# A change to a kernel

A Trainium2 kernel in raw Bass. Each change is traced through the code before it is run; then its result is given, and at the end why.

## The inputs

From the reference program:

~~~python
kernel_name = 'mk_macaron_d2_jaxref_r8_9ea596'
~~~

The reference program's inputs, by name, type and shape:

~~~text
L0_attn_x: float32 [32, 256, 128]
L0_attn_w_qkv: float32 [384, 128]
L0_attn_w_proj: float32 [128, 128]
L0_attn_b_proj: float32 [128]
L0_ffn_W_r: float32 [128, 128]
L0_ffn_W_k: float32 [128, 128]
L0_ffn_W_v: float32 [128, 128]
L0_ffn_mu_r: float32 [128]
L0_ffn_mu_k: float32 [128]
L1_attn_W_qkv: float32 [128, 3072]
L1_attn_b_qkv: float32 [3072]
L1_attn_W_out: float32 [1024, 128]
L1_attn_b_out: float32 [128]
L1_ffn_weight: float32 [128, 128]
L1_ffn_alpha: float32 [1]
L1_ffn_bias: float32 [128]
~~~

## The kernel

This version passes the check below. Parts that the changes do not touch are left out, as marked.

~~~python
from contextlib import ExitStack
import numpy as np
import concourse.bass as bass
from concourse import mybir
F32 = mybir.dt.float32
F32R = mybir.dt.float32r
ALU = mybir.AluOpType
ACT = mybir.ActivationFunctionType
AX_X = mybir.AxisListType.X
P = 128
NB, S, C = 32, 256, 128
J = S // P
H, D = 16, 64
PAIRS = H // 2
G = 2
HG = H // G
PG = PAIRS // G
VW = 96
ATTN0_SCALE = float(1.0 / np.sqrt(8.0).astype(np.float32))
EPS = 1e-5
LOAD = 4
class Step:
    def __init__(self, half, parity):
        self.half, self.parity = half, parity
    def back(self, lag):
        n = self.parity - lag
        return Step(self.half + (n - n % 2) // 2, n % 2)
    @property
    def n(self):
        return self.half * 2 + self.parity
    def within(self, count):
        return not isinstance(self.half, int) or 0 <= self.n < count
def run_steps(eng, count, lag, step):
    for t in range(lag):
        step(Step(t // 2, t % 2))
    with eng.Fori(lag // 2, count // 2) as half:
        step(Step(half, 0))
        step(Step(half, 1))
    for t in range(count, count + lag):
        step(Step(t // 2, t % 2))
def wait(eng, sem, value):
    if isinstance(value, int) and value <= 0:
        return
    eng.wait_ge(sem, value)
def macaron_kernel(nc, x_in, w_qkv0, w_proj0, b_proj0, W_r, W_k, W_v, mu_r, mu_k,
                   W_qkv1, b_qkv1, W_out1, b_out1, w_tern, alpha, bias_tern, pos_t, x_out):
    ctx = ExitStack()
    with ctx:
        def sb(name, shape, dt=F32):
            return ctx.enter_context(nc.sbuf_tensor(name, shape, dt))
        def sem(name):
            return ctx.enter_context(nc.semaphore(name))
# ... lines 53 to 61 left out
        WQ, WK, WV, WP, FR, FK, FV, TW = range(8)
# ... lines 63 to 73 left out
        banks = [ctx.enter_context(nc.psum_tensor(f"bank{i}", [P, 512], F32)) for i in range(8)]
        def halves(b, w=C):
            return banks[b][:, 0:J * w].rearrange("p (j c) -> p j c", j=J)
        block_entry = sem("consts_ready")
        loaded = [sem(f"x_loaded{i}") for i in range(NB // LOAD)]
        stored = sem("x_stored")
        w_loaded = sem("w_loaded")
        bias_loaded = sem("bias_loaded")
        ident_zeroed = sem("ident_zeroed")
        wT_ready = sem("wT_ready")
        w_ready = sem("w_ready")
        chain = sem("dve_chain")
        ln_var = sem("ln_var")
        ln_std = sem("ln_std")
        ln_ready = sem("ln_ready")
        tern_sum = sem("tern_sum")
        xin_v = x_in.rearrange("b (p j) c -> p b (j c)", j=J)
        xout_v = x_out.rearrange("b (p j) c -> p b (j c)", j=J)
# ... lines 92 to 94 left out
        def chained(dve, ins):
            chain_count[0] += 1
            ins.then_inc(chain, 1)
            dve.wait_ge(chain, chain_count[0])
        def setup_sync(sp):
            def load_x(b):
                sp.dma_start(x_flat[:, b:b + LOAD, :], xin_v[:, b:b + LOAD, :]).then_inc(loaded[b // LOAD], 16)
# ... lines 102 to 115 left out
        N_WDMA = 1 + 5 + 2 + 1
        N_BDMA = 3 * J
        def setup_pool(pool):
            pool.memset(ident[:, :], 0.0).then_inc(ident_zeroed, 1)
            pool.wait_ge(ident_zeroed, 1)
            pool.affine_select(out=ident[:, :], in_=ident[:, :], compare_op=ALU.not_equal, fill=1.0, base=0,
                               pattern=[[-1, P]], channel_multiplier=1).then_inc(block_entry, 1)
            pool.memset(xT[:, :, 0:1], 0.0).then_inc(block_entry, 1)
            pool.memset(ones[:, :], 1.0).then_inc(block_entry, 1)
        def setup_pe(pe):
            pe.wait_ge(w_loaded, 16 * N_WDMA)
            pe.wait_ge(block_entry, 3)
            for k in range(8):
                mm = pe.transpose(banks[k // 4][:, (k % 4) * P:(k % 4 + 1) * P], w_raw[:, k, :], ident[:, :])
            mm.then_inc(wT_ready, 1)
            pe.wait_ge(tern_sum, 1)
            pe.matmul(banks[2][:, 0:1], ones[:, :], tern[:, 0:1], start=True, stop=True).then_inc(tern_sum, 1)
        def setup_dve(dve):
            def stats_of(seqs):
                for b in seqs:
                    if b % LOAD == 0:
                        dve.wait_ge(loaded[b // LOAD], 16)
                    for j in range(J):
                        dve.bn_stats(stats[:, b * J + j, :], x[:, b, j, :]).then_inc(chain, 1)
                        chain_count[0] += 1
# ... lines 141 to 166 left out
        N_WREADY = 7
# ... lines 168 to 191 left out
        def layer_consts_act(act, k):
            act.wait_ge(ln_var, k + 1)
            act.activation(rstd[:, :], lnt[:, 0, :], ACT.Sqrt).then_inc(ln_std, 1)
        def normalise(eng, out, n):
            for j in range(J):
                at = n * J + j
                ins = eng.tensor_scalar(out[:, j, :], x_chunks[:, bass.ds(at, 1), :].rearrange("p o c -> p (o c)"),
                                        rstd[:, bass.ds(at, 1)], nbias[:, bass.ds(at, 1)], ALU.mult, ALU.add)
            return ins
        def add_stats(dve, n, sems):
            for j in range(J):
                at = n * J + j
                dve.bn_stats(stats[:, bass.ds(at, 1), :].rearrange("p o s -> p (o s)"),
                             x_chunks[:, bass.ds(at, 1), :].rearrange("p o c -> p (o c)")).then_inc(sems, 1)
        def seq(n):
            return x[:, bass.ds(n, 1), :, :].rearrange("p o j c -> p (o j) c")
        def ffn_layer(layer):
            names = "xn_ready t_ready xT_ready k_ready r_ready relu_ready gate_ready kact_ready kv_ready gated updated stats".split()
            q = {n: sem(f"f{layer}_{n}") for n in names}
            LAG = 6
            T_BANK, K_BANK, R_BANK, KV_BANK = (0, 1), (2, 3), (4, 5), (6, 7)
            PROJECT, VALUE, GATE, UPDATE = 1, 2, 3, 4
            def pool(eng):
                pass
            def pe(eng):
                if layer == 0:
                    eng.wait_ge(w_ready, N_WREADY)
                def step(t):
                    k = t.back(PROJECT)
                    if k.within(NB):
                        s = k.parity
                        eng.wait_ge(q["xT_ready"], k.n + 1)
                        wait(eng, q["relu_ready"], k.n - 1)
                        eng.matmul(banks[K_BANK[s]][:, 0:S], wk_now[:, :], xT[:, s, 1:1 + S], start=True, stop=False)
                        eng.matmul(banks[K_BANK[s]][:, 0:S], wk_prev[:, :], xT[:, s, 0:S], start=False,
                                   stop=True).then_inc(q["k_ready"], 1)
                    v = t.back(VALUE)
                    if v.within(NB):
                        s = v.parity
                        eng.wait_ge(q["kact_ready"], v.n + 1)
                        wait(eng, q["gated"], v.n - 1)
                        for j in range(J):
                            mm = eng.matmul(halves(KV_BANK[s])[:, j, :], kact[:, s, j::J], wT[:, FV, :],
                                            start=True, stop=True)
                        mm.then_inc(q["kv_ready"], 1)
                    if t.within(NB):
                        eng.wait_ge(q["xn_ready"], t.n + 1)
                        wait(eng, q["xT_ready"], t.n - 1)
                        for j in range(J):
                            mm = eng.transpose(halves(T_BANK[t.parity])[:, j, :], xn[:, t.parity, j, :], ident[:, :])
                        mm.then_inc(q["t_ready"], 1)
                    if k.within(NB):
                        s = k.parity
                        wait(eng, q["gate_ready"], k.n - 1)
                        for j in range(J):
                            eng.matmul(halves(R_BANK[s])[:, j, :], xT[:, s, 1 + j::J], wr_now[:, :],
                                       start=True, stop=False)
                            mm = eng.matmul(halves(R_BANK[s])[:, j, :], xT[:, s, j:S:J], wr_prev[:, :],
                                            start=False, stop=True)
                        mm.then_inc(q["r_ready"], 1)
                run_steps(eng, NB, LAG, step)
            def act(eng):
                layer_consts_act(eng, layer)
                def step(t):
                    if t.within(NB):
                        s = t.parity
                        eng.wait_ge(q["t_ready"], t.n + 1)
                        wait(eng, q["r_ready"], t.n - 1)
                        eng.copy(xT[:, s, 1:1 + S].rearrange("c (p j) -> c j p", j=J),
                                 halves(T_BANK[s])).then_inc(q["xT_ready"], 1)
                    k = t.back(PROJECT)
                    if k.within(NB):
                        s = k.parity
                        eng.wait_ge(q["k_ready"], k.n + 1)
                        wait(eng, q["kact_ready"], k.n - 1)
                        eng.activation(relu[:, s, :], banks[K_BANK[s]][:, 0:S], ACT.Relu).then_inc(q["relu_ready"], 1)
                        eng.wait_ge(q["r_ready"], k.n + 1)
                        wait(eng, q["gated"], k.n - 1)
                        eng.activation(gate[:, s, :, :], halves(R_BANK[s]), ACT.Sigmoid).then_inc(q["gate_ready"], 1)
                run_steps(eng, NB, LAG, step)
            def dve(eng):
                def step(t):
                    if t.within(NB):
                        wait(eng, q["t_ready"], t.n - 1)
                        normalise(eng, xn[:, t.parity], t.n).then_inc(q["xn_ready"], 1)
                    u = t.back(UPDATE)
                    if u.within(NB):
                        eng.wait_ge(q["gated"], u.n + 1)
                        eng.tensor_tensor(seq(u.n), seq(u.n), branch[:, u.parity, :, :],
                                          ALU.add).then_inc(q["updated"], 1)
                    g = t.back(GATE)
                    if g.within(NB):
                        s = g.parity
                        eng.wait_ge(q["kv_ready"], g.n + 1)
                        eng.wait_ge(q["gate_ready"], g.n + 1)
                        wait(eng, q["updated"], g.n - 1)
                        eng.tensor_tensor(branch[:, s, :, :], halves(KV_BANK[s]), gate[:, s, :, :],
                                          ALU.mult).then_inc(q["gated"], 1)
                    if u.within(NB):
                        eng.wait_ge(q["updated"], u.n + 1)
                        add_stats(eng, u.n, q["stats"])
                    k = t.back(PROJECT)
                    if k.within(NB):
                        s = k.parity
                        eng.wait_ge(q["relu_ready"], k.n + 1)
                        wait(eng, q["kv_ready"], k.n - 1)
                        eng.tensor_tensor(kact[:, s, :], relu[:, s, :], relu[:, s, :],
                                          ALU.mult).then_inc(q["kact_ready"], 1)
# ... lines 300 to 303 left out
        def tile(at, shape):
            n = int(np.prod(shape))
            v = work[:, at * 2 * S:at * 2 * S + n]
            names = "abcd"[:len(shape)]
            sizes = {k: d for k, d in zip(names[1:], shape[1:])}
            return v.rearrange(f"p ({' '.join(names)}) -> p {' '.join(names)}", **sizes)
# ... lines 310 to 320 left out
        def attn0_layer(layer):
            names = ("xn_ready t_ready xT_ready qk_ready qk_copied v_ready v_copied s_ready max_ready bias_ready "
                     "exp_ready den_ready pT_ready pT_copied o_ready o_copied y_ready updated stats xb_ready").split()
            q = {n: sem(f"a{layer}_{n}") for n in names}
            LAG = 8
            T_BANK, QK_BANK, V_BANK, PT_BANK, O_BANK, Y_BANK, S_BANK = 0, 1, 2, 3, 4, 5, (6, 7)
            TO_CHANNELS, QK, VALUES, SOFTMAX, TURN, WEIGH, OUTPUT = 1, 2, 3, 3, 4, 5, 6
            def pool(eng):
                eng.wait_ge(ln_ready, layer + 1)
                def step(t):
                    if t.within(NB):
                        eng.wait_ge(q["xn_ready"], t.n + 1)
                        eng.tensor_tensor(seq(t.n), seq(t.n), bproj_b[:, :, :], ALU.add).then_inc(q["xb_ready"], 1)
                run_steps(eng, NB, LAG, step)
            def pe(eng):
                def step(t):
# ... lines 337 to 346 left out
                    if o.within(NB):
                        s = o.parity
                        eng.wait_ge(q["pT_copied"], o.n + 1)
                        eng.wait_ge(q["v_copied"], o.n + 1)
                        wait(eng, q["o_copied"], o.n)
                        for j in range(J):
                            for c in range(J):
# ... lines 354 to 365 left out
                    if y.within(NB):
                        eng.wait_ge(q["o_copied"], y.n + 1)
                        wait(eng, q["updated"], y.n)
                        for j in range(J):
# ... lines 370 to 373 left out
                    if r.within(NB):
                        s = r.parity
                        eng.wait_ge(q["exp_ready"], J * (r.n + 1))
                        wait(eng, q["pT_copied"], r.n)
                        for c in range(J):
# ... lines 379 to 388 left out
                    if a.within(NB):
                        s = a.parity
                        eng.wait_ge(q["qk_copied"], a.n + 1)
                        wait(eng, q["exp_ready"], J * (a.n - 1))
                        for j in range(J):
                            mm = eng.matmul(halves(S_BANK[s], S)[:, j, :], qk[:, s, 0, j * P:(j + 1) * P],
# ... lines 395 to 397 left out
            def act(eng):
                layer_consts_act(eng, layer)
                def step(t):
                    a = t.back(QK)
                    if a.within(NB):
                        s = a.parity
                        eng.wait_ge(q["qk_ready"], a.n + 1)
                        wait(eng, q["s_ready"], a.n - 1)
                        eng.copy(qk[:, s, :, :], halves(QK_BANK, S)).then_inc(q["qk_copied"], 1)
                    x_ = t.back(TO_CHANNELS)
                    if x_.within(NB):
                        eng.wait_ge(q["t_ready"], x_.n + 1)
                        wait(eng, q["v_ready"], x_.n - 1)
                        eng.copy(xT[:, x_.parity, 1:1 + S].rearrange("c (p j) -> c j p", j=J),
                                 halves(T_BANK)).then_inc(q["xT_ready"], 1)
                    v = t.back(VALUES)
                    if v.within(NB):
                        eng.wait_ge(q["v_ready"], v.n + 1)
                        wait(eng, q["o_ready"], v.n - 1)
                        eng.copy(vrow[:, v.parity, :, :], halves(V_BANK)).then_inc(q["v_copied"], 1)
                    e = t.back(SOFTMAX)
                    if e.within(NB):
                        s = e.parity
                        eng.wait_ge(q["bias_ready"], e.n + 1)
                        wait(eng, q["pT_ready"], e.n - 1)
                        wait(eng, q["den_ready"], e.n - 1)
                        for j in range(J):
                            eng.activation(prob[:, s, j, :], halves(S_BANK[s], S)[:, j, :], ACT.Exp,
                                           bias=nmax_s[:, s, j:j + 1], scale=ATTN0_SCALE,
                                           accum_out=den[:, s, j:j + 1]).then_inc(q["exp_ready"], 1)
                run_steps(eng, NB, LAG, step)
            def dve(eng):
                def step(t):
                    o = t.back(WEIGH)
                    if o.within(NB):
                        s = o.parity
                        eng.wait_ge(q["den_ready"], o.n + 1)
                        eng.wait_ge(q["o_ready"], o.n + 1)
                        wait(eng, q["y_ready"], o.n - 1)
                        eng.tensor_tensor(orow[:, s, :, :], halves(O_BANK),
                                          rden[:, s, :].unsqueeze(2).to_broadcast([P, J, C]),
                                          ALU.mult).then_inc(q["o_copied"], 1)
                    if t.within(NB):
                        wait(eng, q["t_ready"], t.n - 1)
                        normalise(eng, xn[:, t.parity], t.n).then_inc(q["xn_ready"], 1)
                    r = t.back(TURN)
                    if r.within(NB):
                        eng.wait_ge(q["pT_ready"], r.n + 1)
                        wait(eng, q["o_ready"], r.n - 1)
                        eng.tensor_copy(probT[:, r.parity, :, :], halves(PT_BANK, S)).then_inc(q["pT_copied"], 1)
                    a = t.back(QK)
                    if a.within(NB):
                        eng.wait_ge(q["s_ready"], a.n + 1)
                        eng.tensor_reduce(nmax[:, a.parity, :], halves(S_BANK[a.parity], S), AX_X, ALU.max,
                                          negate=True).then_inc(q["max_ready"], 1)
                    e = t.back(SOFTMAX)
                    if e.within(NB):
                        eng.wait_ge(q["exp_ready"], J * (e.n + 1))
                        wait(eng, q["o_copied"], e.n - 1)
                        eng.reciprocal(rden[:, e.parity, :], den[:, e.parity, :]).then_inc(q["den_ready"], 1)
                    y = t.back(OUTPUT)
                    if y.within(NB):
                        eng.wait_ge(q["y_ready"], y.n + 1)
                        eng.wait_ge(q["xb_ready"], y.n + 1)
                        eng.tensor_tensor(seq(y.n), seq(y.n), halves(Y_BANK), ALU.add).then_inc(q["updated"], 1)
                        eng.wait_ge(q["updated"], y.n + 1)
                        add_stats(eng, y.n, q["stats"])
                    if a.within(NB):
                        eng.wait_ge(q["max_ready"], a.n + 1)
                        wait(eng, q["exp_ready"], J * (a.n - 1))
                        eng.tensor_scalar(nmax_s[:, a.parity, :], nmax[:, a.parity, :], ATTN0_SCALE, None,
                                          ALU.mult).then_inc(q["bias_ready"], 1)
                run_steps(eng, NB, LAG, step)
                eng.wait_ge(q["stats"], J * NB)
            return pool, pe, act, dve
        def tern_layer(layer, last):
            names = "xn_ready t_ready xT_ready y_ready updated stats xb_ready".split()
            q = {n: sem(f"t{layer}_{n}") for n in names}
            LAG = 6
            def pool(eng):
                eng.wait_ge(ln_ready, layer + 1)
                def step(t):
                    if t.within(NB):
                        eng.wait_ge(q["xn_ready"], t.n + 1)
                        eng.tensor_tensor(seq(t.n), seq(t.n), btern_b[:, :, :], ALU.add).then_inc(q["xb_ready"], 1)
                run_steps(eng, NB, LAG, step)
            def pe(eng):
                def step(t):
                    if t.within(NB):
                        eng.wait_ge(q["xn_ready"], t.n + 1)
                        wait(eng, q["xT_ready"], t.n - 1)
                        for j in range(J):
                            mm = eng.transpose(halves(t.parity)[:, j, :], xn[:, t.parity, j, :], ident[:, :])
                        mm.then_inc(q["t_ready"], 1)
                    k = t.back(1)
                    if k.within(NB):
                        s = k.parity
                        eng.wait_ge(q["xT_ready"], k.n + 1)
                        wait(eng, q["updated"], k.n - 1)
                        for j in range(J):
                            mm = eng.matmul(halves(2 + s)[:, j, :], xT[:, s, 1 + j * P:1 + (j + 1) * P], wT[:, TW, :],
                                            start=True, stop=True)
                        mm.then_inc(q["y_ready"], 1)
                run_steps(eng, NB, LAG, step)
            def act(eng):
                layer_consts_act(eng, layer)
                def step(t):
                    if t.within(NB):
                        eng.wait_ge(q["t_ready"], t.n + 1)
                        wait(eng, q["y_ready"], t.n - 1)
                        eng.copy(xT[:, t.parity, 1:1 + S], banks[t.parity][:, 0:S]).then_inc(q["xT_ready"], 1)
                run_steps(eng, NB, LAG, step)
            def dve(eng):
                def step(t):
                    if t.within(NB):
                        wait(eng, q["t_ready"], t.n - 1)
                        normalise(eng, xn[:, t.parity], t.n).then_inc(q["xn_ready"], 1)
                    d = t.back(3)
                    if not last and d.within(NB):
                        eng.wait_ge(q["updated"], d.n + 1)
                        add_stats(eng, d.n, q["stats"])
                    u = t.back(2)
                    if u.within(NB):
                        eng.wait_ge(q["y_ready"], u.n + 1)
                        eng.wait_ge(q["xb_ready"], u.n + 1)
                        eng.tensor_tensor(seq(u.n), seq(u.n), halves(2 + u.parity), ALU.add).then_inc(q["updated"], 1)
                run_steps(eng, NB, LAG, step)
                if not last:
                    eng.wait_ge(q["stats"], J * NB)
            def sync(eng):
                if last:
                    for b in range(0, NB, LOAD):
                        eng.wait_ge(q["updated"], b + LOAD)
                        eng.dma_start(xout_v[:, b:b + LOAD, :], x_flat[:, b:b + LOAD, :]).then_inc(stored, 16)
                    eng.wait_ge(stored, 16 * (NB // LOAD))
            return pool, pe, act, dve, sync
        wqk_hi = sb("wqk_hi", [P, 2, H * D], F32R)
        wqk_lo = sb("wqk_lo", [P, 2, H * D], F32R)
        wv_hi = sb("wv_hi", [P, H * D], F32R)
        wv_lo = sb("wv_lo", [P, H * D], F32R)
        wout = sb("wout", [P, PAIRS, C])
        bqk = sb("bqk", [P, 2, PAIRS])
        bv_b = sb("bv_b", [P, H * D])
        pos = sb("pos", [P, S])
        x_hi = sb("x_hi", [P, 2, S], F32R)
        x_lo = sb("x_lo", [P, 2, S], F32R)
        qk_parts = sb("qk_parts", [P, 2, 4, PAIRS, S], F32R)
        q_twice = qk_parts[:, :, 0, :, :]
        q_rest = qk_parts[:, :, 3, :, :]
        k_ones = qk_parts[:, :, 1, :, :]
        k_parts = qk_parts[:, :, 2, :, :]
        k_sum = sb("k_sum", [P, 2, S])
        v1 = sb("v1", [P, J, H, VW])
        nm1 = sb("nm1", [P, 2, 2 * J])
        m_rows = sb("m_rows", [2 * J, 2, P], F32R)
        p1 = sb("p1", [P, 2, 2, J, S])
        rden1 = sb("rden1", [P, 2, 2, J])
        o1 = tile(0, [J, H, D])
        o1T = tile(4, [PAIRS, S])
        w1_raw = v1[:, :, :, :].rearrange("p j h w -> p (j h w)")
        assert J * H * VW == 3 * H * D
        w1_loaded = sem("w1_loaded")
        w1_scaled = sem("w1_scaled")
        w1_hi = sem("w1_hi")
        w1_lo = sem("w1_lo")
        attn1_zeroed = sem("attn1_zeroed")
        bqk_scaled = sem("bqk_scaled")
        def attn1_setup_sync(sp):
            sp.dma_start(w1_raw[:, :], W_qkv1[:, :]).then_inc(w1_loaded, 16)
            sp.dma_start(wout[:, :, :], W_out1.rearrange("(i p) e -> p i e", p=P)).then_inc(w1_loaded, 16)
            sp.dma_start(pos[0:D, :], pos_t).then_inc(w1_loaded, 16)
            sp.dma_start(pos[D:P, :], pos_t).then_inc(w1_loaded, 16)
            for i in range(2):
                for pr in range(PAIRS):
                    at = i * H * D + pr * P
                    sp.dma_start(bqk[:, i, pr:pr + 1],
                                 b_qkv1[at:at + P].rearrange("(c o) -> c o", o=1)).then_inc(w1_loaded, 16)
            sp.dma_start(bv_b[:, :], b_qkv1[2 * H * D:3 * H * D].rearrange("(o c) -> o c", o=1)
                         .to_broadcast([P, H * D])).then_inc(w1_loaded, 16)
        N_W1DMA = 4 + 2 * PAIRS + 1
        def attn1_setup_act(act):
            act.wait_ge(w1_loaded, 16 * N_W1DMA)
            act.activation(bqk[:, 0, :], bqk[:, 0, :], ACT.Copy, scale=0.125).then_inc(bqk_scaled, 1)
            act.activation(w1_raw[:, 0:H * D], w1_raw[:, 0:H * D], ACT.Copy, scale=0.125).then_inc(w1_scaled, 1)
            act.wait_ge(w1_scaled, 1)
            act.copy(wqk_hi[:, :, :].rearrange("p z c -> p (z c)"), w1_raw[:, 0:2 * H * D]).then_inc(w1_hi, 1)
            act.copy(wv_hi[:, :], w1_raw[:, 2 * H * D:]).then_inc(w1_hi, 1)
        def attn1_setup_pool(pool):
            for tile in (q_rest, k_ones):
                for par in range(2):
                    pool.memset(tile[:, par].bitcast(F32), 0.0).then_inc(attn1_zeroed, 1)
            pool.wait_ge(attn1_zeroed, 4)
            pool.memset(k_ones[D:D + 1, 0, :, :].bitcast(F32), 1.0).then_inc(attn1_zeroed, 1)
            pool.wait_ge(attn1_zeroed, 5)
            pool.memset(k_ones[0:1, 1, :, :].bitcast(F32), 1.0).then_inc(attn1_zeroed, 1)
            pool.wait_ge(attn1_zeroed, 6)
            pool.wait_ge(w1_hi, 1)
            pool.tensor_tensor(wqk_lo[:, :, :].rearrange("p z c -> p (z c)"), w1_raw[:, 0:2 * H * D],
                               wqk_hi[:, :, :].rearrange("p z c -> p (z c)").bitcast(F32),
                               ALU.subtract).then_inc(w1_lo, 1)
            pool.wait_ge(w1_hi, 2)
            pool.tensor_tensor(wv_lo[:, :], w1_raw[:, 2 * H * D:], wv_hi[:, :].bitcast(F32),
                               ALU.subtract).then_inc(w1_lo, 1)
            pool.wait_ge(w1_lo, 2)
            pool.memset(v1[:, :, :, D:VW], 1.0).then_inc(attn1_zeroed, 1)
        def wait_attn1_ready(eng):
            eng.wait_ge(attn1_zeroed, 7)
            eng.wait_ge(w1_lo, 2)
            eng.wait_ge(bqk_scaled, 1)
        class Pair:
            def __init__(self, b, odd, pr):
                self.b, self.odd, self.pr = b, odd, pr
                self.n = b * PAIRS + pr
                self.slot = pr % 2
            def back(self, lag):
                seqs = (lag - self.pr + PAIRS - 1) // PAIRS if lag > self.pr else 0
                return Pair(self.b - seqs, (self.odd + seqs) % 2, (self.pr - lag) % PAIRS)
            @property
            def exists(self):
                return not isinstance(self.b, int) or 0 <= self.b < NB
        def run_pairs(eng, step):
            for b in (0, 1):
                for pr in range(PAIRS):
                    step(Pair(b, b, pr))
            with eng.Fori(1, NB // 2 - 1) as half:
                for odd in (0, 1):
                    for pr in range(PAIRS):
                        step(Pair(half * 2 + odd, odd, pr))
            for b in (NB - 2, NB - 1, NB):
                for pr in range(PAIRS):
                    step(Pair(b, b % 2, pr))
        MISC_USES = [(0, 1, "turn", 0, 1), (1, 0, "turn", 1, 1), (1, 1, "values", 0, 0), (2, 0, "values", 1, 0),
                     (3, 0, "turn", 2, 1), (4, 0, "tokens", 0, -1), (5, 0, "turn", 3, 1), (5, 1, "values", 2, 0),
                     (6, 0, "values", 3, 0), (6, 1, "output", 0, 1), (7, 0, "output", 1, 1), (7, 1, "output", 2, 1)]
        OUT_LAST = 2
        def misc_use(t, place):
            for pr, at, what, part, back in MISC_USES:
                if (pr, at) == (t.pr, place):
                    b = t.b - back
                    if not isinstance(b, int) or 0 <= b < NB:
                        return what, part, b
            return None
        def misc_before(t, place):
            k = [u[:2] for u in MISC_USES].index((t.pr, place))
            b = t.b
            while True:
                k -= 1
                if k < 0:
                    k, b = len(MISC_USES) - 1, b - 1
                if isinstance(b, int) and b < 0:
                    return "tokens", 0, 0
                _, _, what, part, back = MISC_USES[k]
                if not isinstance(b, int) or 0 <= b - back < NB:
                    return what, part, b - back
        def attn1_layer(layer):
            names = ("xn_ready t_ready x_hi_ready x_lo_ready k_ready q_ready q_hi_ready "
                     "q_lo_ready k_sum_ready k_hi_ready k_lo_ready v_ready v_copied max_scored max_ready mT_ready "
                     "mT_copied m_placed scores_ready exp_ready pv_ready rden_ready o_copied oT_ready oT_copied "
                     "y_ready updated stats xb_ready").split()
            q = {n: sem(f"b_{n}") for n in names}
            again_placed = [sem(f"b_again_placed{i}") for i in range(4)]
            Q_BANK, K_BANK, MAX_BANK, MISC, S_BANK, O_BANK = 0, 1, 2, 3, (4, 5), (6, 7)
            HALF = (slice(0, D), slice(D, P))
            VG = J * G
            TG = PAIRS // 2
            SPLIT_Q, MAXIMA, SCORES, WEIGH_ODD = 1, 3, 4, 5
            def o_pair(slot):
                return banks[O_BANK[slot]][:, 0:2 * J * VW].rearrange("p (h j w) -> p h j w", h=2, j=J)
            def pe(eng):
                def scores(u, par):
                    if par == 0:
                        eng.wait_ge(q["m_placed"], 32 * (u.n + 1))
                        eng.wait_ge(q["q_lo_ready"], 2 * (u.n + 1))
                    wait(eng, q["exp_ready"], 2 * u.n + par - 1)
                    for c in range(J):
                        keys = slice(c * P, (c + 1) * P)
                        out = halves(S_BANK[par], S)[:, c, :]
                        eng.matmul(out, k_parts[:, par, u.pr, keys], q_twice[:, par, u.pr, :], start=True, stop=False)
                        mm = eng.matmul(out, k_ones[:, par, u.pr, keys], q_rest[:, par, u.pr, :],
                                        start=False, stop=True)
                    mm.then_inc(q["scores_ready"], 1)
                def project(u, z):
                    if z == 1 and u.pr == 0:
                        eng.wait_ge(q["x_lo_ready"], u.b + 1)
                    wait(eng, q["k_sum_ready"] if z else q["q_lo_ready"], u.n if z else 2 * u.n)
                    cols = slice(u.pr * P, (u.pr + 1) * P)
                    out = banks[K_BANK if z else Q_BANK][:, 0:S]
                    eng.matmul(out, wqk_hi[:, z, cols], x_hi[:, u.odd, :], start=True, stop=False)
                    eng.matmul(out, wqk_hi[:, z, cols], x_lo[:, u.odd, :], start=False, stop=False)
                    eng.matmul(out, wqk_lo[:, z, cols], x_hi[:, u.odd, :], start=False,
                               stop=True).then_inc(q["k_ready"] if z else q["q_ready"], 1)
                def row_max(u, par):
                    if par == 0:
                        eng.wait_ge(again_placed[u.pr % 4], 32 * (2 * u.b + u.pr // 4 + 1))
                        eng.wait_ge(q["k_lo_ready"], 2 * (u.n + 1))
                        wait(eng, q["mT_copied"], u.n)
                    else:
                        eng.wait_ge(q["max_ready"], 2 * u.n + 1)
                    for j in range(J):
                        mm = eng.matmul(halves(MAX_BANK, S)[:, j, :], q_twice[:, par, u.pr, j * P:(j + 1) * P],
                                        k_parts[:, par, u.pr, :], start=True, stop=True)
                    mm.then_inc(q["max_scored"], 1)
                def turn_maxima(u):
                    eng.wait_ge(q["max_ready"], 2 * (u.n + 1))
                    eng.transpose(banks[MAX_BANK][0:2 * J, 0:P], nm1[:, u.slot, :],
                                  ident[:, :]).then_inc(q["mT_ready"], 1)
                def weigh(u, par):
                    eng.wait_ge(q["exp_ready"], 2 * u.n + par + 1)
                    if par == 0:
                        if u.pr % PG == 0:
                            eng.wait_ge(q["v_copied"], u.b * VG + J * (u.pr // PG + 1))
                        wait(eng, q["o_copied"], u.n - 1)
                    for j in range(J):
                        for c in range(J):
                            mm = eng.matmul(o_pair(u.slot)[:, par, j, :], p1[:, u.slot, par, c, j * P:(j + 1) * P],
                                            v1[:, c, 2 * u.pr + par, :], start=(c == 0), stop=(c == J - 1))
                    mm.then_inc(q["pv_ready"], 1)
                def misc(t, place):
                    use = misc_use(t, place)
                    if use is None:
                        return
                    what, part, b = use
                    last, last_part, last_b = misc_before(t, place)
                    if last == "values":
                        eng.wait_ge(q["v_copied"], last_b * VG + last_part + 1)
                    elif last == "turn":
                        eng.wait_ge(q["oT_copied"], last_b * TG + last_part + 1)
                    elif last == "tokens":
                        eng.wait_ge(q["x_lo_ready"], last_b + 1)
                    elif last_part == OUT_LAST:
                        eng.wait_ge(q["updated"], last_b + 1)
                    if what == "values":
                        g, j = part // J, part % J
                        cols = slice(g * HG * D, (g + 1) * HG * D)
                        toks = slice(j * P, (j + 1) * P)
                        out = banks[MISC][:, :]
                        hi, lo = x_hi[:, t.odd, toks], x_lo[:, t.odd, toks]
                        eng.matmul(out, hi, wv_hi[:, cols], start=True, stop=False)
                        eng.matmul(out, hi, wv_lo[:, cols], start=False, stop=False)
                        eng.matmul(out, lo, wv_hi[:, cols], start=False, stop=True).then_inc(q["v_ready"], 1)
                    elif what == "turn":
                        eng.wait_ge(q["o_copied"], b * PAIRS + 2 * (part + 1))
                        for i in range(2):
                            for j in range(J):
                                mm = eng.transpose(banks[MISC][:, (i * J + j) * P:(i * J + j + 1) * P],
                                                   o1[:, j, 4 * part + 2 * i:4 * part + 2 * i + 2, :]
                                                   .rearrange("p h d -> p (h d)"), ident[:, :])
                        mm.then_inc(q["oT_ready"], 1)
                    elif what == "output":
                        if part == 0:
                            eng.wait_ge(q["oT_copied"], TG * (b + 1))
                        j, pairs = ((0, (0, 1, 2, 3)), (0, (4, 5, 6, 7)), (1, range(PAIRS)))[part]
                        for i in pairs:
                            mm = eng.matmul(halves(MISC)[:, j, :], o1T[:, i, j * P:(j + 1) * P],
                                            wout[:, i, :], start=(i == 0), stop=(i == PAIRS - 1))
                        if part == OUT_LAST:
                            mm.then_inc(q["y_ready"], 1)
                    else:
                        turn_tokens(b)
                def turn_tokens(b):
                    eng.wait_ge(q["xn_ready"], b + 1)
                    for j in range(J):
                        mm = eng.transpose(halves(MISC)[:, j, :], xn[:, 0, j, :], ident[:, :])
                    mm.then_inc(q["t_ready"], 1)
                def step(t):
                    m, b, w = t.back(MAXIMA), t.back(SCORES), t.back(WEIGH_ODD)
                    if m.exists:
                        row_max(m, 0)
                    if t.exists:
                        project(t, 1)
                    if w.exists:
                        weigh(w, 1)
                    if m.exists:
                        row_max(m, 1)
                    misc(t, 0)
                    if b.exists:
                        scores(b, 0)
                        scores(b, 1)
                    if m.exists:
                        turn_maxima(m)
                    if t.exists:
                        project(t, 0)
                    misc(t, 1)
                    if b.exists:
                        weigh(b, 0)
                wait_attn1_ready(eng)
                turn_tokens(0)
                run_pairs(eng, step)
            def act(eng):
                layer_consts_act(eng, layer)
                wait_attn1_ready(eng)
                def exp(u, par):
                    eng.wait_ge(q["scores_ready"], 2 * u.n + par + 1)
                    wait(eng, q["pv_ready"], 2 * (u.n - 2) + par + 1)
                    eng.activation(p1[:, u.slot, par, :, :], halves(S_BANK[par], S), ACT.Exp).then_inc(q["exp_ready"], 1)
                def token_hi(b, odd):
                    eng.wait_ge(q["t_ready"], b + 1)
                    eng.copy(x_hi[:, odd, :], banks[MISC][:, 0:S]).then_inc(q["x_hi_ready"], 1)
                def misc(t, place):
                    use = misc_use(t, place)
                    if use is None:
                        return
                    what, part, b = use
                    if what == "turn":
                        eng.wait_ge(q["oT_ready"], b * TG + part + 1)
                        wait(eng, q["y_ready"], b)
                        eng.copy(o1T[:, 2 * part:2 * part + 2, :], halves(MISC, S)).then_inc(q["oT_copied"], 1)
                    elif what == "tokens":
                        token_hi(b, 1 - t.odd)
                def step(t):
                    b = t.back(SCORES)
                    misc(t, 0)
                    if b.exists:
                        exp(b, 0)
                        exp(b, 1)
                    misc(t, 1)
                    if t.exists:
                        eng.wait_ge(q["k_sum_ready"], t.n + 1)
                        for par in range(2):
                            r = HALF[par]
                            eng.copy(k_ones[r, par, t.pr, :], k_sum[r, t.slot, :]).then_inc(q["k_hi_ready"], 1)
                        eng.wait_ge(q["q_ready"], t.n + 1)
                        for par in range(2):
                            r = HALF[par]
                            eng.activation(q_twice[r, par, t.pr, :], banks[Q_BANK][r, 0:S], ACT.Identity,
                                           bias=bqk[r, 0, t.pr:t.pr + 1]).then_inc(q["q_hi_ready"], 1)
                token_hi(0, 0)
                run_pairs(eng, step)
            def dve(eng):
                wait_attn1_ready(eng)
                def norm(u):
                    eng.wait_ge(q["pv_ready"], 2 * (u.n + 1))
                    wait(eng, q["o_copied"], u.n - 1)
                    eng.reciprocal(rden1[:, u.slot, :, :], o_pair(u.slot)[:, :, :, D]).then_inc(q["rden_ready"], 1)
                    eng.wait_ge(q["rden_ready"], u.n + 1)
                    wait(eng, q["oT_ready"], (u.b - 1) * TG + u.pr // 2 + 1)
                    eng.tensor_tensor(o1[:, :, 2 * u.pr:2 * u.pr + 2, :].rearrange("p j h d -> p h j d"),
                                      o_pair(u.slot)[:, :, :, 0:D],
                                      rden1[:, u.slot, :, :].unsqueeze(3).to_broadcast([P, 2, J, D]),
                                      ALU.mult).then_inc(q["o_copied"], 1)
                def reduce(u, par):
                    eng.wait_ge(q["max_scored"], 2 * u.n + par + 1)
                    wait(eng, q["mT_ready"], u.n - 1)
                    eng.tensor_reduce(nm1[:, u.slot, par * J:(par + 1) * J], halves(MAX_BANK, S), AX_X, ALU.max,
                                      negate=True).then_inc(q["max_ready"], 1)
                def token_lo(b, odd):
                    eng.wait_ge(q["x_hi_ready"], b + 1)
                    eng.tensor_tensor(x_lo[:, odd, :], banks[MISC][:, 0:S], x_hi[:, odd, :].bitcast(F32),
                                      ALU.subtract).then_inc(q["x_lo_ready"], 1)
                def misc(t, place):
                    use = misc_use(t, place)
                    if use is None:
                        return
                    what, part, b = use
                    if what == "values":
                        g, j = part // J, part % J
                        cols = slice(g * HG * D, (g + 1) * HG * D)
                        eng.wait_ge(q["v_ready"], b * VG + part + 1)
                        wait(eng, q["pv_ready"], (b - 1) * H + (g + 1) * HG)
                        eng.tensor_tensor(v1[:, j, g * HG:(g + 1) * HG, 0:D],
                                          banks[MISC][:, :].rearrange("p (h d) -> p h d", d=D),
                                          bv_b[:, cols].rearrange("p (h d) -> p h d", d=D),
                                          ALU.add).then_inc(q["v_copied"], 1)
                    elif what == "output" and part == OUT_LAST:
                        eng.wait_ge(q["y_ready"], b + 1)
                        eng.wait_ge(q["xb_ready"], b + 1)
                        eng.tensor_tensor(seq(b), seq(b), halves(MISC), ALU.add).then_inc(q["updated"], 1)
                        eng.wait_ge(q["updated"], b + 1)
                        add_stats(eng, b, q["stats"])
                    elif what == "tokens":
                        token_lo(b, 1 - t.odd)
                def step(t):
                    h, m, w = t.back(SPLIT_Q), t.back(MAXIMA), t.back(WEIGH_ODD)
                    if t.pr == 3 and (not isinstance(t.b, int) or t.b < NB - 1):
                        eng.wait_ge(q["t_ready"], t.b + 1)
                        normalise(eng, xn[:, 0], t.b + 1).then_inc(q["xn_ready"], 1)
                    if m.exists:
                        reduce(m, 0)
                    if h.exists:
                        for par in range(2):
                            r = HALF[par]
                            eng.wait_ge(q["q_hi_ready"], 2 * h.n + par + 1)
                            eng.scalar_tensor_tensor(out=q_rest[r, par, h.pr, :], in0=banks[Q_BANK][r, 0:S],
                                                     scalar=bqk[r, 0, h.pr:h.pr + 1],
                                                     in1=q_twice[r, par, h.pr, :].bitcast(F32),
                                                     op0=ALU.add, op1=ALU.subtract).then_inc(q["q_lo_ready"], 1)
                    if m.exists:
                        reduce(m, 1)
                    misc(t, 0)
                    if m.exists:
                        eng.wait_ge(q["mT_ready"], m.n + 1)
                        wait(eng, q["m_placed"], 32 * (m.n - 1))
                        eng.tensor_copy(m_rows[:, m.slot, :], banks[MAX_BANK][0:2 * J, 0:P]).then_inc(q["mT_copied"], 1)
                    if t.exists:
                        eng.wait_ge(q["k_ready"], t.n + 1)
                        wait(eng, q["k_lo_ready"], 2 * (t.n - 1))
                        wait(eng, q["k_hi_ready"], 2 * (t.n - 1))
                        eng.scalar_tensor_tensor(out=k_sum[:, t.slot, :], in0=banks[K_BANK][:, 0:S],
                                                 scalar=bqk[:, 1, t.pr:t.pr + 1], in1=pos[:, :], op0=ALU.add,
                                                 op1=ALU.add).then_inc(q["k_sum_ready"], 1)
                    if w.exists:
                        norm(w)
                    misc(t, 1)
                normalise(eng, xn[:, 0], 0).then_inc(q["xn_ready"], 1)
                token_lo(0, 0)
                run_pairs(eng, step)
                eng.wait_ge(q["stats"], J * NB)
            def pool(eng):
                eng.wait_ge(ln_ready, layer + 1)
                def step(t):
                    if not t.exists:
                        return
                    for par in range(2):
                        r = HALF[par]
                        eng.wait_ge(q["k_hi_ready"], 2 * t.n + par + 1)
                        wait(eng, q["k_lo_ready"], 2 * t.n + par)
                        eng.tensor_tensor(k_parts[r, par, t.pr, :], k_sum[r, t.slot, :],
                                          k_ones[r, par, t.pr, :].bitcast(F32), ALU.subtract).then_inc(q["k_lo_ready"], 1)
                    if t.pr == 2:
                        eng.wait_ge(q["k_lo_ready"], 2 * (t.n + 1))
                        eng.wait_ge(q["xn_ready"], t.b + 1)
                        eng.tensor_tensor(seq(t.b), seq(t.b), bout_b[:, :, :], ALU.add).then_inc(q["xb_ready"], 1)
                run_pairs(eng, step)
            def sync(eng):
                def step(t):
                    h, m = t.back(SPLIT_Q), t.back(MAXIMA)
                    if h.exists:
                        for par in range(2):
                            r, o = HALF[par], HALF[1 - par]
                            eng.wait_ge(q["q_hi_ready"], 2 * h.n + par + 1)
                            eng.wait_ge(q["k_hi_ready"], 2 * h.n + par + 1)
                            eng.dma_start(qk_parts[o, par, 0:3:2, h.pr, :].bitcast(F32),
                                          qk_parts[r, par, 0:2, h.pr, :].bitcast(F32)
                                          ).then_inc(again_placed[h.pr % 4], 16)
                    if m.exists:
                        eng.wait_ge(q["mT_copied"], m.n + 1)
                        for par, row in ((0, D), (1, 0)):
                            eng.dma_start(q_rest[row:row + 1, par, m.pr, :].bitcast(F32)
                                          .rearrange("o (j p) -> o j p", j=J),
                                          m_rows[par * J:(par + 1) * J, m.slot, :].bitcast(F32)
                                          ).then_inc(q["m_placed"], 16)
                run_pairs(eng, step)
            return pool, pe, act, dve, sync
        ffn_a = ffn_layer(0)
        attn_b = attn0_layer(1)
        ffn_c = ffn_layer(2)
        tern_d = tern_layer(3, last=False)
        attn_e = attn1_layer(4)
        tern_f = tern_layer(5, last=True)
        layers = (ffn_a, attn_b, ffn_c, tern_d, attn_e, tern_f)
        block = ctx.enter_context(nc.Block())
        @block.sync
        def _(sp):
            setup_sync(sp)
            attn1_setup_sync(sp)
            attn_e[4](sp)
            tern_f[4](sp)
        @block.gpsimd
        def _(pool):
            setup_pool(pool)
            for layer in layers:
                if layer is ffn_c:
                    attn1_setup_pool(pool)
                layer[0](pool)
        @block.tensor
        def _(pe):
            setup_pe(pe)
            for layer in layers:
                layer[1](pe)
        @block.scalar
        def _(act):
            for layer in layers:
                if layer is attn_b:
                    attn1_setup_act(act)
                layer[2](act)
        @block.vector
        def _(dve):
            setup_dve(dve)
            for layer in layers:
                layer_consts_dve(dve)
                layer[3](dve)
_INS = ['L0_attn_x', 'L0_attn_w_qkv', 'L0_attn_w_proj', 'L0_attn_b_proj', 'L0_ffn_W_r', 'L0_ffn_W_k', 'L0_ffn_W_v',
        'L0_ffn_mu_r', 'L0_ffn_mu_k', 'L1_attn_W_qkv', 'L1_attn_b_qkv', 'L1_attn_W_out', 'L1_attn_b_out',
        'L1_ffn_weight', 'L1_ffn_alpha', 'L1_ffn_bias']
def position_table():
    positions = np.arange(S, dtype=np.float32)[:, None]
    div = np.exp(np.arange(0, D, 2, dtype=np.float32) * np.float32(-(np.log(10000.0) / D)))
    table = np.zeros((S, D), np.float32)
    table[:, 0::2] = np.sin(positions * div)
    table[:, 1::2] = np.cos(positions * div)
    return np.ascontiguousarray(table.reshape(P, J, D).transpose(2, 1, 0).reshape(D, S))
def kernel(**inputs):
    import concourse.bacc as _bacc
    from concourse.bass_utils import run_bass_kernel_spmd as _run
    nc = _bacc.Bacc("TRN2", target_bir_lowering=False, num_devices=1)
    arrays, args = {}, []
    for name in _INS:
        a = np.ascontiguousarray(inputs[name])
        arrays[f"in_{name}"] = a
        args.append(nc.dram_tensor(f"in_{name}", a.shape, mybir.dt.from_np(a.dtype), kind="ExternalInput").ap())
    arrays["position_table"] = position_table()
    args.append(nc.dram_tensor("position_table", (D, S), F32, kind="ExternalInput").ap())
    args.append(nc.dram_tensor("out", (NB, S, C), F32, kind="ExternalOutput").ap())
    macaron_kernel(nc, *args)
    r = _run(nc, [arrays], core_ids=[0])
    return r.results[0]["out"]
~~~

## The check

Each version is built for the chip and then run in the instruction-level simulator with its race detector on. The run must end, and the outputs must be finite and agree with the reference within bounds. A version can fail by a data race, a semaphore race, a deadlock, NaN or inf, wrong values, a read of memory that it has not written, or a refusal by the build. The simulator fills memory that was never written with NaN and refuses most reads of bytes that still belong to an earlier tile.

## Change 1, to the kernel above

~~~diff
--- before.py
+++ after.py
@@ -626,9 +626,10 @@
             for b in (NB - 2, NB - 1, NB):
                 for pr in range(PAIRS):
                     step(Pair(b, b % 2, pr))
-        MISC_USES = [(0, 1, "turn", 0, 1), (1, 0, "turn", 1, 1), (1, 1, "values", 0, 0), (2, 0, "values", 1, 0),
-                     (3, 0, "turn", 2, 1), (4, 0, "tokens", 0, -1), (5, 0, "turn", 3, 1), (5, 1, "values", 2, 0),
-                     (6, 0, "values", 3, 0), (6, 1, "output", 0, 1), (7, 0, "output", 1, 1), (7, 1, "output", 2, 1)]
+            step(Pair(NB + 1, 1, 0))
+        MISC_USES = [(0, 0, "output", 2, 2), (0, 1, "turn", 0, 1), (1, 1, "values", 0, 0), (2, 0, "turn", 1, 1),
+                     (3, 0, "values", 1, 0), (4, 0, "turn", 2, 1), (4, 1, "tokens", 0, -1), (5, 0, "values", 2, 0),
+                     (6, 0, "turn", 3, 1), (6, 1, "values", 3, 0), (7, 0, "output", 0, 1), (7, 1, "output", 1, 1)]
         OUT_LAST = 2
         def misc_use(t, place):
             for pr, at, what, part, back in MISC_USES:
@@ -652,21 +653,22 @@
         def attn1_layer(layer):
             names = ("xn_ready t_ready x_hi_ready x_lo_ready k_ready q_ready q_hi_ready "
                      "q_lo_ready k_sum_ready k_hi_ready k_lo_ready v_ready v_copied max_scored max_ready mT_ready "
-                     "mT_copied m_placed scores_ready exp_ready pv_ready rden_ready o_copied oT_ready oT_copied "
+                     "mT_copied scores_ready exp_ready pv_ready rden_ready o_copied oT_ready oT_copied "
                      "y_ready updated stats xb_ready").split()
             q = {n: sem(f"b_{n}") for n in names}
+            m_placed = [sem(f"b_m_placed{i}") for i in range(2)]
             again_placed = [sem(f"b_again_placed{i}") for i in range(4)]
             Q_BANK, K_BANK, MAX_BANK, MISC, S_BANK, O_BANK = 0, 1, 2, 3, (4, 5), (6, 7)
             HALF = (slice(0, D), slice(D, P))
             VG = J * G
             TG = PAIRS // 2
-            SPLIT_Q, MAXIMA, SCORES, WEIGH_ODD = 1, 3, 4, 5
+            SPLIT_Q, MAXIMA, SCORES, WEIGH_ODD = 1, 3, 5, 6
             def o_pair(slot):
                 return banks[O_BANK[slot]][:, 0:2 * J * VW].rearrange("p (h j w) -> p h j w", h=2, j=J)
             def pe(eng):
                 def scores(u, par):
                     if par == 0:
-                        eng.wait_ge(q["m_placed"], 32 * (u.n + 1))
+                        eng.wait_ge(m_placed[u.slot], 32 * (u.b * (PAIRS // 2) + u.pr // 2 + 1))
                         eng.wait_ge(q["q_lo_ready"], 2 * (u.n + 1))
                     wait(eng, q["exp_ready"], 2 * u.n + par - 1)
                     for c in range(J):
@@ -886,7 +888,7 @@
                     misc(t, 0)
                     if m.exists:
                         eng.wait_ge(q["mT_ready"], m.n + 1)
-                        wait(eng, q["m_placed"], 32 * (m.n - 1))
+                        wait(eng, m_placed[m.slot], 32 * (m.b * (PAIRS // 2) + m.pr // 2))
                         eng.tensor_copy(m_rows[:, m.slot, :], banks[MAX_BANK][0:2 * J, 0:P]).then_inc(q["mT_copied"], 1)
                     if t.exists:
                         eng.wait_ge(q["k_ready"], t.n + 1)
@@ -935,7 +937,7 @@
                             eng.dma_start(q_rest[row:row + 1, par, m.pr, :].bitcast(F32)
                                           .rearrange("o (j p) -> o j p", j=J),
                                           m_rows[par * J:(par + 1) * J, m.slot, :].bitcast(F32)
-                                          ).then_inc(q["m_placed"], 16)
+                                          ).then_inc(m_placed[m.slot], 16)
                 run_pairs(eng, step)
             return pool, pe, act, dve, sync
         ffn_a = ffn_layer(0)
~~~

### Trace

1. Hunks in order.
   - `run_pairs`: adds `step(Pair(NB + 1, 1, 0))`, one more trip on PE, act, dve, pool and sync.
   - `MISC_USES`: same twelve uses of PSUM bank 3, rescheduled; "output" part 2 moves to place (0, 0) with back 2.
   - Names: `q["m_placed"]` becomes a list of two semaphores.
   - Lags: `SCORES` 4 to 5, `WEIGH_ODD` 5 to 6.
   - PE `scores`, DVE copy to `m_rows`, sync DMA: use `m_placed[slot]` with per-slot counts.

2. `m_placed` counts. Pair n = 8b+pr has slot pr%2, so it is use b*4+pr//2 of its slot. Each use adds 2×16 = 32. Pair 0: `scores` waits 32; pair 1 waits 32 on the other semaphore; pair 2 waits 64; pair 255 waits 32*(31*4+3+1) = 4096. The copy for pair 2 waits 32 (pair 0 placed); for pairs 0 and 1 the value is 0 and `wait` skips it.
   Can another pair's DMAs fill the count? Completion is not ordered between DMAs, as the Trainium skill's DMA page states. Pair n+2's DMAs need `q["mT_copied"]`, and the DVE copy before it waits for all of pair n's 32. Pair n+1 increments the other semaphore. Only the full count of a use can meet its wait.

3. `scores` now runs at step n+5, with `turn_maxima` of n+1 already issued at n+4. A single semaphore would have mixed n and n+1; the split closes that. No read of `q["m_placed"]` remains in the printed code.

4. Longer life of `qk_parts`. It is indexed by `pr`, so reuse comes at n+8. `q_twice` and `k_ones` of n+8 follow `q_ready`/`k_ready` of n+8, from PE `project` at step n+8; PE issued `scores` of n at n+5. The PSUM page of the Trainium skill says matmuls start and complete in program order, so the reads of n are over. `k_parts` follows `k_hi_ready`, the `again_placed` DMA follows `q_hi_ready`, and the row DMA into `q_rest` follows `mT_copied` of n+8: all downstream of the same PE point.

5. `p1`, S banks and O banks. PE order of `pv_ready`: (u,0) at the end of step u+5, (u,1) at u+6, (u+1,0) after it; so counts 2u+1, 2u+2, 2u+3 as before. `exp(u, par)` waits 2(u-2)+par+1, covering the same slot. `weigh(u, 0)` waits `o_copied` u-1, so the norm of u-2 has left the bank; that norm is at DVE step u+4. S banks keep `exp_ready` 2u+par-1.

6. `Pair.back(6)`: pr=0 gives seqs (6+7)//8 = 1 and pr 2 of the previous sequence; pr=5 gives seqs 1, pr 7. In the b = 32 trip the last `w` is pr 5, pair (31, 7). At Pair(33, 1, 0), lags 1, 3, 5 and 6 all give b = 32, which `exists` rejects. Only `misc` at (0, 0) acts there.

7. Is each use in time? Norm of pair pr runs at step pr+6.
   - Turn 0 at (0, 1): pairs 0, 1, normed at steps 6, 7 of the previous sequence.
   - Turn 1 at (2, 0): pair 3 normed at step 9, that is (1).
   - Turn 2 at (4, 0): pair 5 at (3). Turn 3 at (6, 0): pair 7 at (5), whose `weigh(w, 1)` is early in PE step 5.
   None waits for a norm behind itself.

8. Values. `v1` group 0 of sequence b waits `pv_ready` (b-1)*16+8, reached by `weigh` of pair 3, par 1, at step (1), before `misc(t, 1)`. Group 1 waits for (b-1)*16+16, reached by pair 7, par 1 at step (5), which PE issues before `misc(t, 0)` at (5, 0). Both fit in program order. Readers: pair 0's `weigh` at step 5 needs values 0 and 1, from (1, 1) and (3, 0); pair 4's at the next (1) needs parts 2 and 3, from (5, 0) and (6, 1). `v_copied` still rises in part order 0, 1, 2, 3.

9. Bank 3 handovers by `misc_before`, middle trip:
   - (0,0) after (7,1): output part 1 to part 2 of the same sequence, t.b-2; no wait is needed between PE writes, and nothing reads yet.
   - (0,1) after part 2: `updated` for t.b-2, made by DVE at (0, 0).
   - (1,1) and (3,0) after turns: `oT_copied`. (2,0), (4,0), (6,0), (7,0) after values: `v_copied`.
   - (4,1) after turn 2; (5,0) after tokens: `x_lo_ready` t.b+2; (6,1) after turn 3.
   Output part 2's `start=True` clears the bank's bits, not data; column half j=0 ended its group in part 1, so its sum survives.

10. `o1T`: act's turn copy for b = t.b-1 waits `y_ready` b, satisfied by output part 2 of t.b-2 at (0, 0), ahead of (0, 1). Output 0 at (7, 0) waits `oT_copied` 4(b+1), from turn 3 at (6, 0). `o1` reuse: norm of pair 0 of the next sequence at (6) follows turn 0 at (0, 1).

11. Edges. b=0: (1,1) walks past absent uses to `("tokens", 0, 0)`, wait 1. b=1: (0,1) skips absent outputs and finds values 3 of 0. b=0, (4,1): tokens 1 after values 1. The loop starts at b=2, giving output 2 of sequence 0, `y_ready` 1. b=32: (2,0) skips values 32 and finds turn 0; (7,0) finds turn 3 of 31. b=33: output 2 of 31, then DVE updates and completes `stats` at J*NB = 64.

12. Tokens at (4, 1): `xn_ready` t.b+2 comes from DVE at `t.pr == 3`. `x_hi[1 - odd]` was last read by values 3 of t.b-1 and earlier projections, before this transpose on PE. Act and dve reach misc 1 of step 4 after step-4 work that PE issues before its own misc 1 (project, scores, `weigh(w, 1)`). No cycle appears.

13. Final update: DVE at (0, 0) waits `xb_ready` b+1, made by pool at pr 2 of sequence b, far earlier. The next layer's PE writes need its `xn_ready`, which DVE raises only after this update. The omitted `layer_consts_dve` lines are not judged; they follow the `stats` wait in DVE order.

14. Weighing: no fault found. The riskiest new access is the `v1` overwrite at (1, 1) and (5, 0), with just one PE position to spare; `wait(eng, q["pv_ready"], (b - 1) * H + (g + 1) * HG)` closes it, and step 8 shows it is reachable. The forecast is a pass.

Verdict before the run: it passes the check (chance of passing: 93 in 100).

### Result

The version passed the check.

## Why change 1 passed

A near version failed with a semaphore race:

~~~text
SemaphoreRace: PE (I-2161) waits for semaphore $194 b_m_placed >= 32, which can be met by SP (I-115) (incremented it to 16), SP (I-116) (incremented it to 32) and also by SP (I-124) (incremented it to 48), SP (I-125) (incremented it to 64): on hardware the wait may pass after either.
~~~

From that version to this one:

~~~diff
--- before.py
+++ after.py
@@ -654,7 +654,8 @@
             names = ("xn_ready t_ready x_hi_ready x_lo_ready k_ready q_ready q_hi_ready "
                      "q_lo_ready k_sum_ready k_hi_ready k_lo_ready v_ready v_copied max_scored max_ready mT_ready "
-                     "mT_copied m_placed scores_ready exp_ready pv_ready rden_ready o_copied oT_ready oT_copied "
+                     "mT_copied scores_ready exp_ready pv_ready rden_ready o_copied oT_ready oT_copied "
                      "y_ready updated stats xb_ready").split()
             q = {n: sem(f"b_{n}") for n in names}
+            m_placed = [sem(f"b_m_placed{i}") for i in range(2)]
             again_placed = [sem(f"b_again_placed{i}") for i in range(4)]
             Q_BANK, K_BANK, MAX_BANK, MISC, S_BANK, O_BANK = 0, 1, 2, 3, (4, 5), (6, 7)
@@ -668,5 +669,5 @@
                 def scores(u, par):
                     if par == 0:
-                        eng.wait_ge(q["m_placed"], 32 * (u.n + 1))
+                        eng.wait_ge(m_placed[u.slot], 32 * (u.b * (PAIRS // 2) + u.pr // 2 + 1))
                         eng.wait_ge(q["q_lo_ready"], 2 * (u.n + 1))
                     wait(eng, q["exp_ready"], 2 * u.n + par - 1)
@@ -888,5 +889,5 @@
                     if m.exists:
                         eng.wait_ge(q["mT_ready"], m.n + 1)
-                        wait(eng, q["m_placed"], 32 * (m.n - 1))
+                        wait(eng, m_placed[m.slot], 32 * (m.b * (PAIRS // 2) + m.pr // 2))
                         eng.tensor_copy(m_rows[:, m.slot, :], banks[MAX_BANK][0:2 * J, 0:P]).then_inc(q["mT_copied"], 1)
                     if t.exists:
@@ -937,5 +938,5 @@
                                           .rearrange("o (j p) -> o j p", j=J),
                                           m_rows[par * J:(par + 1) * J, m.slot, :].bitcast(F32)
-                                          ).then_inc(q["m_placed"], 16)
+                                          ).then_inc(m_placed[m.slot], 16)
                 run_pairs(eng, step)
             return pool, pe, act, dve, sync
~~~

The place most likely to break is the wait in `scores`. With `SCORES` at 5, PE issues `turn_maxima` of pair n+1 in trip n+4, before `scores` of pair n in trip n+5. The two row DMAs of pair n+1 can then be in flight while PE waits for pair n.

The near version counted both pairs on one semaphore. Its message says that `b_m_placed >= 32` can be met by I-115 and I-116 (16, 32) and also by I-124 and I-125 (48, 64); these are likely the DMAs of pairs 0 and 1. Its DVE wait was `32 * (m.n - 1)`, which is 0 for pair 1 and holds nothing back. The Trainium skill's DMA page gives the rule: with two DMAs in flight on one semaphore, early engine completions of the later one can fill the count.

In the kernel before the change, lag 4 put `turn_maxima` of n+1 after `scores` of n within one trip.

Now pair n+1 increments the other semaphore. Pair n+2 shares pair n's semaphore, but its `m_rows` copy first passes `wait(eng, m_placed[m.slot], 32 * (m.b * (PAIRS // 2) + m.pr // 2))`, which is 32 for pair 2, and its DMAs wait for `mT_copied`. Only pair n's full 32 can complete its wait.

On a chip. No chip run of this version is shown, and a pass in the simulator leaves that open.

The trace in hindsight. The forecast was right. Steps 2 and 3 decided it: they found `turn_maxima` of n+1 issued before `scores` of n, and recounted 32, 64 and 4096 correctly.

Step 12 is false in "last read by values 3 of t.b-1 and earlier projections": values 3 is at (6, 1), and the projections of pair 7 follow in trip 7. They still precede (4, 1) of the next sequence, so its conclusion stands.

Step 14 is false in "just one PE position to spare" for (1, 1): `row_max(m, 1)`, both `scores`, `turn_maxima` and `project(t, 0)` lie between. It fits (5, 0), where only `row_max(m, 1)` does.

The near version's failure lay in `m_placed`, not in `v1`, which step 14 called riskiest. The pass agrees with the step 13 reading around the unprinted `layer_consts_dve`.

To carry over. When a larger pipeline lag lets a later pair's DMAs be issued before an earlier pair's wait, check whether both count on one semaphore. With one semaphore per slot, check also that the slot's next DMA is held until the previous use's full count has arrived.
